# A change to a kernel

A Trainium2 kernel in raw Bass. Each change is traced through the code before it is run; then its result is given, and at the end why.

## The inputs

From the reference program:

~~~python
kernel_name = 'mk_seq_postln_d1_jaxref_r4_f91004'
_drawn_inputs = setup_inputs
def setup_inputs(seed: int=0):
    np.random.seed(seed)
    _w = jnp.asarray
    def _L0_attn_setup():
        import jax, jax.numpy as jnp
        import numpy as np
        B_SZ, L, D, N, R = (2, 512, 512, 128, 128)
        key = jax.random.key(seed)
        ks = jax.random.split(key, 8)
        s = lambda k, shape: jax.random.normal(k, shape, jnp.float32) * 0.02
        return {'x': jax.random.normal(ks[0], (B_SZ, L, D), jnp.float32), 'norm_w': jnp.ones((D,), jnp.float32), 'select_proj_w': s(ks[1], (D, D)), 'select_proj_b': jnp.zeros((D,), jnp.float32), 'select_gate': jnp.ones((D,), jnp.float32), 'x_proj_w': s(ks[2], (R + 2 * N, D)), 'dt_proj_w': s(ks[3], (D, R)), 'dt_proj_b': jnp.zeros((D,), jnp.float32), 'A_log': s(ks[4], (D, N)), 'D_param': jnp.ones((D,), jnp.float32), 'out_proj_w': s(ks[5], (D, D))}
    _L0_attn_in = _L0_attn_setup()
    def _L0_ffn_setup():
        import jax, jax.numpy as jnp
        import numpy as np
        DIM_IN = 512
        DIM_HIDDEN = 2048
        key = jax.random.key(seed)
        k_x, k_g, k_u, k_d = jax.random.split(key, 4)
        s_in = 1.0 / np.sqrt(DIM_IN)
        s_hid = 1.0 / np.sqrt(DIM_HIDDEN)
        x = jax.random.normal(k_x, (4, 512, DIM_IN), dtype=jnp.float32)
        w_gate = jax.random.uniform(k_g, (DIM_HIDDEN, DIM_IN), jnp.float32, -s_in, s_in)
        w_up = jax.random.uniform(k_u, (DIM_HIDDEN, DIM_IN), jnp.float32, -s_in, s_in)
        w_down = jax.random.uniform(k_d, (DIM_IN, DIM_HIDDEN), jnp.float32, -s_hid, s_hid)
        return {'x': x, 'w_gate': w_gate, 'w_up': w_up, 'w_down': w_down}
    _L0_ffn_in = _L0_ffn_setup()
    _d = {'L0_attn_x': _L0_attn_in['x'], 'L0_attn_norm_w': _L0_attn_in['norm_w'], 'L0_attn_select_proj_w': _L0_attn_in['select_proj_w'], 'L0_attn_select_proj_b': _L0_attn_in['select_proj_b'], 'L0_attn_select_gate': _L0_attn_in['select_gate'], 'L0_attn_x_proj_w': _L0_attn_in['x_proj_w'], 'L0_attn_dt_proj_w': _L0_attn_in['dt_proj_w'], 'L0_attn_dt_proj_b': _L0_attn_in['dt_proj_b'], 'L0_attn_A_log': _L0_attn_in['A_log'], 'L0_attn_D_param': _L0_attn_in['D_param'], 'L0_attn_out_proj_w': _L0_attn_in['out_proj_w'], 'L0_ffn_w_gate': _L0_ffn_in['w_gate'], 'L0_ffn_w_up': _L0_ffn_in['w_up'], 'L0_ffn_w_down': _L0_ffn_in['w_down']}
    _x0 = _d['L0_attn_x']
    _d['L0_attn_x'] = jax.random.normal(jax.random.fold_in(jax.random.key(seed), 1), (2, 1024, 512), dtype=_x0.dtype)
    del _x0
    return _d
def setup_inputs(seed=0):
    import zlib
    import numpy as np
    out = dict(_drawn_inputs(seed))
    spreads = {'L0_attn_norm_w': (1.0, 0.2),
     'L0_attn_select_proj_b': (0.0, 0.8),
     'L0_attn_select_gate': (1.0, 0.6),
     'L0_attn_dt_proj_b': (0.0, 0.8),
     'L0_attn_D_param': (1.0, 0.2)}
    factors = {'L0_attn_dt_proj_w': 8.0, 'L0_attn_A_log': 38.692}
    for name, (base, spread) in spreads.items():
        noise = np.random.default_rng([zlib.crc32(name.encode()), seed]).standard_normal(out[name].shape)
        drawn = base * np.exp(spread * noise) if base else spread * noise
        out[name] = jnp.asarray(drawn.astype(out[name].dtype))
    for name, factor in factors.items():
        out[name] = (out[name] * factor).astype(out[name].dtype)
    return out
~~~

## The kernel

This version passes the check below. Parts that the changes do not touch are left out, as marked.

~~~python
from contextlib import ExitStack
import concourse.bass as bass
from concourse import mybir
BATCH, SEQ, D, N, R, HID = 2, 1024, 512, 128, 128, 2048
P = 128
KB = D // P
TB = 128
CHUNKS = SEQ // TB
TC = BATCH * TB
TOK = BATCH * SEQ
HB = HID // P
XP = R + 2 * N
NV = 4
G = 4
GP = P // G
BS = 8
BLOCKS = SEQ // BS
PER_CHUNK = TB // BS
WIN = 2 * GP
WINDOWS = SEQ // WIN
H_RING = 6
U_RING = 5
E_RING = 4
CZ_RING = 3
W_RING = 2
WT = 2 * KB * P
TILES = HB + 2 * KB
SLOTS = 2
HB_RING = 4
TILES_14 = 3
TILES_IN_A = 8
P_SLOT = {2: 1, 5: 2, 8: 3}
EXP_SLOT = {0: 0, 3: 1, 6: 2, 9: 3}
EMPTIED_BY = {"ms": "root", "sel": "gate", "xp": "xpc", "dtp": "pre", "ut": "utc", "yt": "ymc", "outp": "ln1",
              "vt": "vtc", "gu": "act", "down": "dnc", "back": "ln2"}
PARTS = {"sel": 2, "outp": 2, "gu": 2, "down": 4}
AHEAD = ("ms", "sel", "xp", "dtp", "ut")
PIECES = ("xn", "xs", "c1", "c2", "c3", "c4", "xd", "ya", "gm", "gp")
GROUP = 2 * SLOTS
# ... lines 40 to 55 left out
LAST = CHUNKS - 1
UNITS = CHUNKS + 1
def halves(x):
    return (0, 1) if x < LAST else (x - LAST,)
def stages_behind(x):
    both, ws, wide = x < LAST, halves(x), int(x < LAST - 1)
# ... lines 62 to 67 left out
    for w in ws:
        yield from [("yt", w, 2 + wide), ("ymc", w, 2)]
        if x == UNITS - 1:
            for j in range(TILES_IN_A, HB):
                yield "tile", j, 0
        yield from [("outp", 2 * w, 3), ("outp", 2 * w + 1, 3 + wide), ("ln1", w, 2 * w if both else 4)]
    for w in ws:
        yield from [("vt", w, 3), ("vtc", w, 2)]
    first, second = (2, 2 + wide) if both else (0, 2)
# ... lines 77 to 107 left out
        first = stage in EMPTIED_BY and j % PARTS.get(stage, 1) == 0
# ... lines 109 to 134 left out
def build(nc, xT, x_rows, vecs, d_row, sel_wT, xproj_wT, dt_wT, out_wT, A_log, gu_w, down_w, out_rows):
    f32 = mybir.dt.float32
    ALU = mybir.AluOpType
    ACT = mybir.ActivationFunctionType
    ctx = ExitStack()
    with ctx:
        def sb(name, shape):
            return ctx.enter_context(nc.sbuf_tensor(name, shape, f32))
        def ps(name, shape):
            return ctx.enter_context(nc.psum_tensor(name, shape, f32))
        def sem(name):
            return ctx.enter_context(nc.semaphore(name))
        ident = sb("ident", [P, P])
        mean_mat = sb("mean_mat", [P, P])
        spread = sb("spread", [P, GP])
        one = sb("one", [P, 1])
# ... lines 151 to 158 left out
        A = sb("A", [P, KB, N])
# ... lines 160 to 162 left out
        w_out = sb("w_out", [P, KB, D])
        dt = [sb(f"dt{i}", [P, KB, TC]) for i in range(2)]
        BCt = [sb(f"BCt{i}", [P, 2, TC]) for i in range(2)]
        dexp = sb("dexp", [P, E_RING, BATCH * BS, GP])
        a = [sb(f"a{i}", [P, BATCH, BS, D]) for i in range(2)]
        u_bc = sb("u_bc", [P, U_RING, BATCH * D])
        h = sb("h", [P, H_RING, BATCH * D])
        cz = sb("cz", [P, GP * (CZ_RING * BATCH * BS + 1)])
        U = sb("U", [P, KB, TC])
        pre = sb("pre", [P, 2, TC])
        t_both = sb("t_both", [P, 2, 2, TC])
# ... lines 174 to 177 left out
        y_sb = sb("y_sb", [P, 2, D])
# ... lines 179 to 192 left out
        def x_tok(x, w):
            return flat_U[:, 0:D] if x == LAST else x_tok_all[:, w, :]
        def v(x, w):
            return flat_U[:, D:] if x == LAST else v_all[:, w, :]
        def ymodT(x, w):
            return w_dt[:, :] if x == LAST else ymodT_all[:, w, :]
        def squares(x):
            if x == LAST:
                return pre[:, :, :].rearrange("p k t -> p (k t)")
            return gated_all[:, KB:KB + 2, :, :].rearrange("p b w t -> p (b w t)")
        def vT(x):
            if x == LAST:
                return flat_xp[:, 0:D].rearrange("p (k t) -> p k t", k=KB)
            if x > LAST:
                return vT_all[:, :, 1, :]
            return vT_all[:, :, :, :].rearrange("p k w t -> p k (w t)")
        def vT_of(x, w):
            return vT_all[:, :, w, :] if x < LAST else vT(x)
        def hidden(x, blocks):
            if x == LAST:
                return flat_sel.rearrange("p (b t) -> p b t", b=HB)[:, blocks, :]
            if x > LAST:
                return gated_all[:, blocks, 1, :]
            return gated_all[:, :, :, :].rearrange("p b w t -> p b (w t)")[:, blocks, :]
        def columns_of(x):
            return P * len(halves(x))
        def tile_of(x, j):
            if x == LAST:
                return tiles_14[j % TILES_14]
            if x > LAST:
                flat = a[j // TILES_IN_A % 2][:, :, :, :].rearrange("p b t d -> p (b t d)")
                return flat[:, j % TILES_IN_A * WT:(j % TILES_IN_A + 1) * WT]
            return w_ring[:, (TILES * x + j) % W_RING, :]
        def loaded(x, j):
            if x == LAST:
                return d_w14[j % TILES_14], 16 * (j // TILES_14 + 1)
            if x > LAST:
                return d_w15[j % (2 * TILES_IN_A)], 16 * (j // (2 * TILES_IN_A) + 1)
            return d_w[(TILES * x + j) % W_RING], 16 * ((TILES * x + j) // W_RING + 1)
        def window_of(x, w):
            return 2 * min(x, LAST) + w
        banks = ps("banks", [P, 8, D])
        p_ps = banks[:, 0:G, :]
        m_ps = banks[:, G:G + BATCH, :]
        y_ps = banks[:, 6, :]
        work = banks[:, 7, :]
        u_scratch = nc.dram_tensor("u_scratch", [SEQ, BATCH, D], f32, kind="Internal").ap()
# ... lines 240 to 244 left out
        d_u = [sem(f"d_u{i}") for i in range(U_RING)]
        d_w = [sem(f"d_w{i}") for i in range(W_RING)]
        d_w14 = [sem(f"d_w14_{i}") for i in range(TILES_14)]
        d_w15 = [sem(f"d_w15_{i}") for i in range(2 * TILES_IN_A)]
        s_const, s_ident, s_zero, s_spread, s_gates, s_A = (
            sem(s) for s in ("s_const", "s_ident", "s_zero", "s_spread", "s_gates", "s_A"))
        s_work = sem("s_work")
        s_dexp, s_p, s_exp, s_cz, s_m, s_h, s_y, s_ycp = (
            sem(s) for s in ("s_dexp", "s_p", "s_exp", "s_cz", "s_m", "s_h", "s_y", "s_ycp"))
        s_sq, s_xw, s_ms, s_rms, s_xn, s_sel, s_mask, s_xs, s_xp, s_dtp = (
            sem(s) for s in ("s_sq", "s_xw", "s_ms", "s_rms", "s_xn", "s_sel", "s_mask", "s_xs", "s_xp", "s_dtp"))
        s_soft, s_relu, s_c1, s_c2, s_dt, s_u, s_ut = (
            sem(s) for s in ("s_soft", "s_relu", "s_c1", "s_c2", "s_dt", "s_u", "s_ut"))
# ... lines 258 to 274 left out
        first_scan = sum(1 for stage, x, _ in turns if stage in AHEAD and x == 0)
        def bank(stage, x, j):
            turn = turns[stage, x, j]
            if turn < first_scan:
                return banks_before[turn % len(banks_before)]
            if turn >= first_tail:
                return banks_behind[(turn - first_tail) % len(banks_behind)]
            return work
        def free(stage, x, j):
            turn = turns[stage, x, j]
            if turn < first_scan:
                return turn - len(banks_before) + 1
            if turn >= first_tail:
                return max(first_tail, turn - len(banks_behind) + 1)
            return turn
        def emptied(stage, x, j):
            return turns[stage, x, j] + 1
# ... lines 292 to 299 left out
            def x_window(x, w):
                if x == LAST:
                    e.wait_ge(s_ut, BATCH * CHUNKS)
                elif x:
                    e.wait_ge(s_outp, 2 * min(x, LAST) - 1 + w)
                e.dma_start(x_tok(x, w), x_rows[window_of(x, w)]).then_inc(d_xt[w], 16)
# ... lines 306 to 346 left out
        def piece_behind(e, x, stage, j):
# ... lines 348 to 363 left out
            elif stage == "gm":
                e.wait_ge(s_sg, 2 * (n + 1))
                e.tensor_tensor(pair, pair, sg[:, ring, 0:columns_of(x)], ALU.mult).then_inc(s_gm, 1)
            elif stage == "gp":
                e.wait_ge(s_gm, n + 1)
                e.tensor_tensor(pair, pair, up[:, ring, 0:columns_of(x)], ALU.mult).then_inc(s_gated, 1)
        def gpsimd(e):
            e.memset(ident[:, :], 0.0).then_inc(s_ident, 1)
            e.wait_ge(s_ident, 1)
            e.affine_select(out=ident[:, :], in_=ident[:, :], compare_op=ALU.not_equal, fill=1.0, base=0,
                            pattern=[[-1, P]], channel_multiplier=1).then_inc(s_ident, 1)
            e.memset(cz[:, :], 0.0).then_inc(s_zero, 1)
            e.memset(h[:, H_RING - 1, :], 0.0).then_inc(s_zero, 1)
            e.wait_ge(s_ident, 2)
            e.tensor_tensor(spread[:, :], ident[:, 0:GP], ident[:, GP:2 * GP], ALU.add).then_inc(s_spread, 1)
            for g in (2, 3):
                e.wait_ge(s_spread, g - 1)
                e.tensor_tensor(spread[:, :], spread[:, :], ident[:, g * GP:(g + 1) * GP], ALU.add
                                ).then_inc(s_spread, 1)
            e.wait_ge(s_spread, 3)
            def diagonals(k, blk):
                q = KB * blk + k
                if blk % PER_CHUNK == 0:
                    e.wait_ge(s_dt, 2 * (blk // PER_CHUNK) + k // 2 + 1)
                if q >= E_RING:
                    e.wait_ge(s_p, q - E_RING + 1)
                first = BS * (blk % PER_CHUNK)
                steps = dt[blk // PER_CHUNK % 2][:, k, :].rearrange("p (b t) -> p b t", b=BATCH)[:, :, first:first + BS]
                shape = [P, BATCH, BS, GP]
                e.tensor_tensor(dexp[:, q % E_RING, :, :].rearrange("p (b t) j -> p b t j", b=BATCH),
                                spread[:, :].unsqueeze(1).unsqueeze(1).to_broadcast(shape),
                                steps.unsqueeze(3).to_broadcast(shape), ALU.mult).then_inc(s_dexp, 1)
            for blk in range(2):
                for k in range(KB):
                    diagonals(k, blk)
            for t in range(SEQ):
                c, blk, s = t // TB, t // BS, t % BS
                if s % 2 == 0:
                    if blk + 2 < BLOCKS:
                        e.wait_ge(s_m, BATCH * (t + 1))
                        diagonals(s // 2, blk + 2)
                else:
                    for slot in range(SLOTS * (t % TB - 1), SLOTS * (t % TB + 1)):
                        for stage, x, j in plans[c].get(slot, ()):
                            if stage in PIECES:
                                e.wait_ge(s_m, BATCH * (t + 1))
                            piece_before(e, x, stage, j)
                            piece_behind(e, x, stage, j)
        def vector(e):
# ... lines 413 to 418 left out
            e.wait_ge(d_vec, 16)
            e.tensor_scalar(half_gate[:, :], sel_g, 0.5, None, ALU.mult).then_inc(s_gates, 1)
            e.wait_ge(s_gates, 1)
            e.tensor_tensor(half_gate_bias[:, :], half_gate[:, :], sel_b, ALU.mult).then_inc(s_gates, 1)
            for slot in sorted(plans[-1]):
                for stage, x, j in plans[-1][slot]:
                    piece_before(e, x, stage, j)
            e.wait_ge(s_work, first_scan)
            e.wait_ge(s_zero, 2)
            for t in range(SEQ):
                c, blk, s, tl = t // TB, t // BS, t % BS, t % TB
                if s == 0:
                    e.wait_ge(s_exp, KB * (blk + 1))
                for b in range(BATCH):
                    if t:
                        e.wait_ge(s_h, BATCH * (t - 1) + b + 1)
                    e.tensor_tensor(m_ps[:, b, :], a[blk % 2][:, b, s, :],
                                    h[:, (t - 1) % H_RING, b * D:(b + 1) * D], ALU.mult).then_inc(s_m, 1)
                e.wait_ge(d_u[t % U_RING], 16 * (t // U_RING + 1))
                if t >= H_RING:
                    e.wait_ge(s_y, t - H_RING + 1)
                if tl == 0:
                    e.wait_ge(s_work, emptied("xp", c, 0))
                for b in range(BATCH):
                    e.wait_ge(s_m, BATCH * t + b + 1)
                    part = slice(b * D, (b + 1) * D)
                    e.scalar_tensor_tensor(h[:, t % H_RING, part], u_bc[:, t % U_RING, part],
                                           BCt[c % 2][:, 0, b * TB + tl:b * TB + tl + 1], m_ps[:, b, :], ALU.mult, ALU.add
                                           ).then_inc(s_h, 1)
            for slot in sorted(plans[CHUNKS]):
                for stage, x, j in plans[CHUNKS][slot]:
                    piece_behind(e, x, stage, j)
        def scalar(e):
            def log_table():
                e.preload_act_table_set("natural_log_exp_and_others")
            def before(x, stage, j):
                T = dt[x % 2]
# ... lines 456 to 461 left out
                elif stage == "sq":
                    e.wait_ge(d_x, 16 * (x + 1))
                    if x >= 2:
                        e.wait_ge(s_dexp, KB * PER_CHUNK * (x - 1))
                        e.wait_ge(s_u, 2 * (x - 1))
                    e.activation(T[:, :, :], U[:, :, :], ACT.Square).then_inc(s_sq, 1)
                    e.wait_ge(s_sq, x + 1)
                    if x == 0:
                        e.wait_ge(d_vec, 16)
                    for k in range(KB):
                        e.activation(U[:, k, :], U[:, k, :], ACT.Copy, scale=norm_w[:, k:k + 1]).then_inc(s_xw, 1)
                elif stage == "root":
                    log_table()
# ... lines 475 to 477 left out
                    else:
                        e.wait_ge(s_dtp, 2 * x)
                    e.activation(rstd[:, :], bank("ms", x, 0)[:, 0:TC], ACT.Ln, bias=eps_rms[:, :]).then_inc(s_work, 1)
                    e.wait_ge(s_work, emptied("ms", x, 0))
                    e.activation(rstd[:, :], rstd[:, :], ACT.Exp, scale=-0.5).then_inc(s_rms, 1)
                elif stage == "gate":
                    e.wait_ge(s_sel, 2 * x + j + 1)
                    if x == 0 and j == 0:
                        e.wait_ge(s_gates, 2)
                    for k in (2 * j, 2 * j + 1):
                        last = e.activation(T[:, k, :], bank("sel", x, j)[:, k % 2 * TC:(k % 2 + 1) * TC], ACT.Tanh,
                                            bias=half_gate_bias[:, k:k + 1], scale=half_gate[:, k:k + 1])
                    last.then_inc(s_work, 1)
                elif stage == "mask":
                    e.wait_ge(s_work, emptied("sel", x, j))
                    e.activation(T[:, both, :], T[:, both, :], ACT.Identity, bias=half[:, :], scale=0.5
                                 ).then_inc(s_mask, 1)
                elif stage == "xpc":
                    e.wait_ge(s_xp, 3 * x + j + 1)
                    if j < 2:
                        if x >= 2:
                            e.wait_ge(*((s_cz, PER_CHUNK * (x - 1)) if j else (s_h, BATCH * TB * (x - 1))))
                        dst = BCt[x % 2][:, j, :]
                    else:
                        e.wait_ge(s_xn, 2 * (x + 1))
                        dst = xp_out[:, :]
                    e.activation(dst, bank("xp", x, j)[:, 0:TC], ACT.Copy).then_inc(s_work, 1)
                elif stage == "pre":
                    e.wait_ge(s_dtp, 2 * x + j + 1)
                    if 2 * x + j:
                        e.wait_ge(s_dt, 2 * x + j)
                    for i in range(2):
                        last = e.activation(pre[:, i, :], bank("dtp", x, j)[:, i * TC:(i + 1) * TC], ACT.Identity,
                                            bias=dt_b[:, 2 * j + i:2 * j + i + 1])
                    last.then_inc(s_work, 1)
                elif stage == "soft":
                    n = 5 * (2 * x + j)
                    log_table()
                    e.wait_ge(s_work, emptied("dtp", x, j))
                    if 2 * x + j:
                        e.wait_ge(s_c2, 2 * x + j)
# ... lines 519 to 538 left out
            def layer_norm(src, turn, x, w, n):
# ... lines 540 to 553 left out
                e.activation(rows, rows, ACT.Copy, scale=stat[:, 4:5]).then_inc(s_ln, 1)
            def place_free(x, j, ahead):
                gone = j - ahead
                if gone < HB:
                    e.wait_ge(s_gu, HB * x + gone + 1)
                else:
                    e.wait_ge(s_down, 4 * KB * x + 2 * (gone - HB) + 2)
            def behind(x, stage, j):
                if stage == "tile":
# ... lines 563 to 567 left out
                    elif x == LAST:
                        if j == 0:
                            e.wait_ge(s_xp, 3 * CHUNKS)
                        elif j == 1:
                            e.wait_ge(s_dexp, KB * PER_CHUNK * LAST)
                            e.wait_ge(s_u, 2 * LAST)
                        elif j == 2:
                            e.wait_ge(d_us, 16 * BATCH * CHUNKS)
                        else:
                            place_free(x, j, TILES_14)
                    elif j < TILES_IN_A:
                        e.wait_ge(s_m, BATCH * (SEQ - BS))
                    elif j < 2 * TILES_IN_A:
                        e.wait_ge(s_m, BATCH * SEQ)
                    else:
                        place_free(x, j, 2 * TILES_IN_A)
                    src = gu_w[j] if j < HB else down_w[(j - HB) // 2, (j - HB) % 2]
                    e.dma_start(tile_of(x, j), src).then_inc(loaded(x, j)[0], 16)
                elif stage == "ymc":
                    e.wait_ge(s_yt, window_of(x, j) + 1)
                    if x == LAST:
                        e.wait_ge(s_dtp, 2 * CHUNKS)
                    elif x and j == halves(x)[0]:
                        e.wait_ge(s_down, 4 * KB * min(x, LAST))
                    e.activation(ymodT(x, j), bank("yt", x, j), ACT.Copy).then_inc(s_work, 1)
                elif stage == "ln1":
                    e.wait_ge(s_outp, window_of(x, j) + 1)
                    if x == LAST:
                        e.wait_ge(s_dt, 2 * CHUNKS)
                    layer_norm(bank("outp", x, j), emptied("outp", x, j), x, j, norms[stage, x, j])
                elif stage == "vtc":
# ... lines 599 to 605 left out
                elif stage == "act":
# ... lines 607 to 612 left out
                    if x == LAST and j == 0:
                        e.wait_ge(s_sel, 2 * CHUNKS)
                    e.activation(gate, src[:, 0:cols], ACT.Tanh, scale=0.5).then_inc(s_th, 1)
                    e.activation(hidden(x, j), src[:, 0:cols], ACT.Copy)
                    e.activation(up[:, ring, 0:cols], src[:, TC:TC + cols], ACT.Copy).then_inc(s_work, 1)
                    e.wait_ge(s_th, n + 1)
                    e.activation(gate, gate, ACT.Identity, bias=half[:, :], scale=0.5).then_inc(s_sg, 1)
                elif stage == "dnc":
                    e.wait_ge(s_down, 4 * (KB * x + j + 1))
                    e.activation(vT(x)[:, j, :], bank("down", x, j)[:, 0:columns_of(x)], ACT.Copy).then_inc(s_work, 1)
                elif stage == "ln2":
                    e.wait_ge(s_back, window_of(x, j) + 1)
                    layer_norm(bank("back", x, j), emptied("back", x, j), x, j, norms[stage, x, j])
                    e.wait_ge(s_ln, 6 * (norms[stage, x, j] + 1))
                    e.dma_start(out_rows[window_of(x, j)], v(x, j)).then_inc(d_out[j], 16)
            def columns(blk):
                c, first = blk // PER_CHUNK, BS * (blk % PER_CHUNK)
                if blk % PER_CHUNK == 0:
                    e.wait_ge(s_work, emptied("xp", c, 0))
                if blk >= CZ_RING:
                    e.wait_ge(s_y, BS * (blk - CZ_RING + 1))
                width = GP * BATCH * BS
                start = GP - 1 + width * (blk % CZ_RING)
                e.activation(cz[:, start:start + width].rearrange("p (b t z) -> p b t z", b=BATCH, z=GP)[:, :, :, 0],
                             BCt[c % 2][:, 1, :].rearrange("p (b t) -> p b t", b=BATCH)[:, :, first:first + BS], ACT.Copy
                             ).then_inc(s_cz, 1)
            def exponents(blk, k, src):
                e.wait_ge(s_p, KB * blk + k + 1)
                if blk >= 2:
                    e.wait_ge(s_m, BATCH * BS * (blk - 1))
                dst = a[blk % 2][:, :, :, k * P:(k + 1) * P].rearrange("p b t (g j) -> p g (b t) j", g=G)
                e.activation(dst, src.rearrange("p g (r j) -> p g r j", j=GP), ACT.Exp, scale=-1.0
                             ).then_inc(s_exp, 1)
            def window(w):
                e.wait_ge(s_y, WIN * (w + 1))
                if w >= 2:
                    e.wait_ge(s_ya, w - 1)
                e.activation(y_sb[:, w % 2, :], y_ps, ACT.Copy).then_inc(s_ycp, 1)
            log_table()
            for slot in sorted(plans[-1]):
                for stage, x, j in plans[-1][slot]:
                    before(x, stage, j)
                    if stage == "x_in":
                        e.wait_ge(d_alog, 16)
                        e.activation(A[:, :, :], A[:, :, :], ACT.Exp).then_inc(s_A, 1)
            e.wait_ge(s_zero, 1)
            columns(0)
            columns(1)
            for k in range(KB):
                exponents(0, k, (p_ps, banks[:, G:, :])[k % 2])
            for t in range(SEQ):
                c, blk, s = t // TB, t // BS, t % BS
                if t >= WIN and t % WIN == 2:
                    window(t // WIN - 1)
                if s == 5 and blk + 2 < BLOCKS:
                    columns(blk + 2)
                if t == SEQ - BS + 2:
                    for j in range(TILES_IN_A):
                        behind(LAST + 1, "tile", j)
                for i in range(SLOTS):
                    if SLOTS * s + i in EXP_SLOT and blk + 1 < BLOCKS:
                        exponents(blk + 1, EXP_SLOT[SLOTS * s + i], p_ps)
                    for stage, x, j in plans[c].get(SLOTS * (t % TB) + i, ()):
                        behind(x, stage, j)
                        before(x, stage, j)
# ... lines 678 to 681 left out
        def tensor(e):
            def product(dst, pairs):
                for i, (w, x) in enumerate(pairs):
                    last = e.matmul(dst, w, x, start=i == 0, stop=i == len(pairs) - 1)
                return last
            def take(stage, x, j):
                count = free(stage, x, j)
                if count > 0:
                    e.wait_ge(s_work, count)
                return bank(stage, x, j)
            def before(x, stage, j):
                T = dt[x % 2]
                if stage == "ms":
                    dst = take(stage, x, j)
                    if x == 0:
                        e.wait_ge(s_const, 6)
                    e.wait_ge(s_sq, x + 1)
                    product(dst[:, 0:TC], [(mean_mat[:, :], T[:, k, :]) for k in range(KB)]).then_inc(s_ms, 1)
                elif stage == "sel":
                    dst = (bank if j % 2 else take)(stage, x, j // 2)
                    if x == 0 and j == 0:
                        e.wait_ge(d_wsel, 16)
                    e.wait_ge(s_xn, 2 * (x + 1))
                    last = product(dst[:, j % 2 * TC:(j % 2 + 1) * TC],
                                   [(w_sel[:, k, j * P:(j + 1) * P], U[:, k, :]) for k in range(KB)])
                    if j % 2:
                        last.then_inc(s_sel, 1)
                elif stage == "xp":
                    dst = take(stage, x, j)
                    if x == 0 and j == 0:
                        e.wait_ge(d_wxp, 16)
                    e.wait_ge(s_xs, 2 * (x + 1))
                    m = (1, 2, 0)[j]
                    product(dst[:, 0:TC], [(w_xp[:, k, m * P:(m + 1) * P], U[:, k, :]) for k in range(KB)]
                            ).then_inc(s_xp, 1)
                elif stage == "dtp":
                    dst = take(stage, x, j)
                    if x == 0 and j == 0:
                        e.wait_ge(d_wdt, 16)
                    e.wait_ge(s_work, emptied("xp", x, 2))
                    for i in range(2):
                        m = 2 * j + i
                        last = e.matmul(dst[:, i * TC:(i + 1) * TC], w_dt[:, m * P:(m + 1) * P], xp_out[:, :], start=True,
                                        stop=True)
                    last.then_inc(s_dtp, 1)
                elif stage == "ut":
                    dst = take(stage, x, j)
                    if x == 0 and j == 0:
                        e.wait_ge(s_ident, 2)
                    e.wait_ge(s_u, 2 * (x + 1))
                    for k in range(KB):
                        last = e.matmul(dst[:, k * P:(k + 1) * P], U[:, k, j * TB:(j + 1) * TB], ident[:, :], start=True,
                                        stop=True)
                    last.then_inc(s_ut, 1)
            def behind(x, stage, j):
                cols = columns_of(x)
                if stage == "yt":
                    dst = take(stage, x, j)
                    e.wait_ge(s_ya, window_of(x, j) + 1)
                    for k in range(KB):
                        last = e.matmul(dst[:, k * P:(k + 1) * P], v(x, j)[:, k * P:(k + 1) * P], ident[:, :], start=True,
                                        stop=True)
                    last.then_inc(s_yt, 1)
                elif stage == "outp":
                    w, second = j // 2, j % 2
                    dst = (bank if second else take)(stage, x, w)
                    if x == 0 and j == 0:
                        e.wait_ge(d_wout, 16)
                    e.wait_ge(s_work, emptied("yt", x, w))
                    if second:
                        e.wait_ge(d_xt[w], 16 * (min(x, LAST) + 1))
# ... lines 753 to 776 left out
                elif stage == "down":
# ... lines 778 to 780 left out
                    if sub == 0:
                        e.wait_ge(*loaded(x, HB + 2 * m + part))
                    for i in range(HB // 4):
                        hb = part * (HB // 2) + sub * (HB // 4) + i
                        if m == 0:
                            e.wait_ge(s_gated, HB // 2 * x + hb // 2 + 1)
                        last = e.matmul(dst, tile[:, sub * (HB // 4) + i, :], hidden(x, hb), start=hb == 0,
                                        stop=hb == HB - 1)
                    last.then_inc(s_down, 1)
                elif stage == "back":
                    dst = take(stage, x, j)
                    e.wait_ge(s_work, emptied("down", x, KB - 1))
                    e.matmul(dst, ident[:, :], v(x, j), start=True, stop=False)
                    first = P * halves(x).index(j)
                    for k in range(KB):
                        last = e.matmul(dst[:, k * P:(k + 1) * P], vT(x)[:, k, first:first + P], ident[:, :], start=False,
                                        stop=k == KB - 1)
                    last.then_inc(s_back, 1)
            def exponents(blk, k, dst):
                q = KB * blk + k
                if q >= 2:
                    e.wait_ge(s_exp, q - (1 if blk == 0 else 0))
                e.wait_ge(s_dexp, q + 1)
                for g in range(G):
                    rows = slice(g * GP, (g + 1) * GP)
                    last = e.matmul(dst[:, g, :], A[rows, k, :], dexp[rows, q % E_RING, :, :].rearrange("p r j -> p (r j)"),
                                    start=True, stop=True)
                last.then_inc(s_p, 1)
            def y_row(t):
                blk, i = t // BS, t % WIN // 2
                if t % WIN == 0 and t:
                    e.wait_ge(s_ycp, t // WIN)
                e.wait_ge(s_cz, blk + 1)
                e.wait_ge(s_h, BATCH * (t + 1))
                for b in range(BATCH):
                    entry = (blk % CZ_RING * BATCH + b) * BS + t % BS
                    first = GP * entry + GP - 1 - i
                    group = 2 * (t % 2) + b
                    last = e.matmul(y_ps[group * GP:(group + 1) * GP, :], cz[:, first:first + GP],
                                    h[:, t % H_RING, b * D:(b + 1) * D], start=i == 0, stop=i == GP - 1)
                last.then_inc(s_y, 1)
            for slot in sorted(plans[-1]):
                for stage, x, j in plans[-1][slot]:
                    before(x, stage, j)
            e.wait_ge(s_A, 1)
            for k in range(KB):
                if k == 1:
                    e.wait_ge(s_work, first_scan)
                exponents(0, k, (p_ps, banks[:, G:, :])[k % 2])
            exponents(1, 0, p_ps)
            for t in range(SEQ):
                c, blk, s = t // TB, t // BS, t % BS
                for i in range(SLOTS):
                    if SLOTS * s + i in P_SLOT and blk + 1 < BLOCKS:
                        exponents(blk + 1, P_SLOT[SLOTS * s + i], p_ps)
                    if SLOTS * s + i == SLOTS * BS - 1 and blk + 2 < BLOCKS:
                        exponents(blk + 2, 0, p_ps)
                    if i == 0 and t % 2 == 0 and t:
                        y_row(t - 2)
                        y_row(t - 1)
                    for stage, x, j in plans[c].get(SLOTS * (t % TB) + i, ()):
                        behind(x, stage, j)
                        before(x, stage, j)
            y_row(SEQ - 2)
            y_row(SEQ - 1)
            e.wait_ge(s_exp, KB * BLOCKS)
            for slot in sorted(plans[CHUNKS]):
                for stage, x, j in plans[CHUNKS][slot]:
                    behind(x, stage, j)
# ... lines 850 to 855 left out
def kernel(L0_attn_x, L0_attn_norm_w, L0_attn_select_proj_w, L0_attn_select_proj_b, L0_attn_select_gate,
# ... lines 857 to 861 left out
    def T(w):
        return np.ascontiguousarray(np.asarray(w).T)
# ... lines 864 to 884 left out
    args = [nc.dram_tensor(k, a.shape, mybir.dt.from_np(a.dtype), kind="ExternalInput").ap()
            for k, a in arrays.items()]
    out = nc.dram_tensor("out_rows", (WINDOWS, P, D), mybir.dt.float32, kind="ExternalOutput").ap()
    build(nc, *args, out)
    r = run_bass_kernel_spmd(nc, [arrays], core_ids=[0])
    rows = r.results[0]["out_rows"].reshape(WINDOWS, 2, BATCH, GP, D).transpose(2, 0, 3, 1, 4)
    return np.ascontiguousarray(rows).reshape(BATCH, SEQ, D)
~~~

## The check

Each version is built for the chip and then run in the instruction-level simulator with its race detector on. The run must end, and the outputs must be finite and agree with the reference within bounds. A version can fail by a data race, a semaphore race, a deadlock, NaN or inf, wrong values, a read of memory that it has not written, or a refusal by the build. The simulator fills memory that was never written with NaN and refuses most reads of bytes that still belong to an earlier tile.

## Change 1, to the kernel above

~~~diff
--- before.py
+++ after.py
@@ -13,9 +13,14 @@
 NV = 4
 G = 4
 GP = P // G
-BS = 8
+BS = 4
+PAIR = 2
+COLS = BATCH * BS * GP
 BLOCKS = SEQ // BS
+TILES_P = KB // PAIR * BLOCKS
 PER_CHUNK = TB // BS
+A_RING = 4
+CS = 8
 WIN = 2 * GP
 WINDOWS = SEQ // WIN
 H_RING = 6
@@ -28,9 +33,12 @@
 SLOTS = 2
 HB_RING = 4
 TILES_14 = 3
-TILES_IN_A = 8
-P_SLOT = {2: 1, 5: 2, 8: 3}
-EXP_SLOT = {0: 0, 3: 1, 6: 2, 9: 3}
+TILES_IN_A = 16
+def exp_slot(q):
+    return max(4 * q - 8 * (A_RING - 1), 2 * (q - 2))
+EXP_AT = {exp_slot(q): q for q in range(2, TILES_P)}
+P_AT = {exp_slot(q) - (2 if exp_slot(q) > 2 * (q - 2) else 0): q for q in range(2, TILES_P)}
+DEXP_AHEAD = 8
 EMPTIED_BY = {"ms": "root", "sel": "gate", "xp": "xpc", "dtp": "pre", "ut": "utc", "yt": "ymc", "outp": "ln1",
               "vt": "vtc", "gu": "act", "down": "dnc", "back": "ln2"}
 PARTS = {"sel": 2, "outp": 2, "gu": 2, "down": 4}
@@ -68,7 +76,7 @@
     for w in ws:
         yield from [("yt", w, 2 + wide), ("ymc", w, 2)]
         if x == UNITS - 1:
-            for j in range(TILES_IN_A, HB):
+            for j in range(TILES_IN_A - TILES_IN_A // A_RING, HB):
                 yield "tile", j, 0
         yield from [("outp", 2 * w, 3), ("outp", 2 * w + 1, 3 + wide), ("ln1", w, 2 * w if both else 4)]
     for w in ws:
@@ -163,11 +171,11 @@
         w_out = sb("w_out", [P, KB, D])
         dt = [sb(f"dt{i}", [P, KB, TC]) for i in range(2)]
         BCt = [sb(f"BCt{i}", [P, 2, TC]) for i in range(2)]
-        dexp = sb("dexp", [P, E_RING, BATCH * BS, GP])
-        a = [sb(f"a{i}", [P, BATCH, BS, D]) for i in range(2)]
+        dexp = sb("dexp", [P, E_RING, PAIR * BATCH, BS, GP])
+        a = sb("a", [P, A_RING, BATCH, BS, D])
         u_bc = sb("u_bc", [P, U_RING, BATCH * D])
         h = sb("h", [P, H_RING, BATCH * D])
-        cz = sb("cz", [P, GP * (CZ_RING * BATCH * BS + 1)])
+        cz = sb("cz", [P, GP * (CZ_RING * BATCH * CS + 1)])
         U = sb("U", [P, KB, TC])
         pre = sb("pre", [P, 2, TC])
         t_both = sb("t_both", [P, 2, 2, TC])
@@ -220,14 +228,14 @@
             if x == LAST:
                 return tiles_14[j % TILES_14]
             if x > LAST:
-                flat = a[j // TILES_IN_A % 2][:, :, :, :].rearrange("p b t d -> p (b t d)")
+                flat = a[:, :, :, :, :].rearrange("p i b t d -> p (i b t d)")
                 return flat[:, j % TILES_IN_A * WT:(j % TILES_IN_A + 1) * WT]
             return w_ring[:, (TILES * x + j) % W_RING, :]
         def loaded(x, j):
             if x == LAST:
                 return d_w14[j % TILES_14], 16 * (j // TILES_14 + 1)
             if x > LAST:
-                return d_w15[j % (2 * TILES_IN_A)], 16 * (j // (2 * TILES_IN_A) + 1)
+                return d_w15[j % TILES_IN_A], 16 * (j // TILES_IN_A + 1)
             return d_w[(TILES * x + j) % W_RING], 16 * ((TILES * x + j) // W_RING + 1)
         def window_of(x, w):
             return 2 * min(x, LAST) + w
@@ -245,7 +253,7 @@
         d_u = [sem(f"d_u{i}") for i in range(U_RING)]
         d_w = [sem(f"d_w{i}") for i in range(W_RING)]
         d_w14 = [sem(f"d_w14_{i}") for i in range(TILES_14)]
-        d_w15 = [sem(f"d_w15_{i}") for i in range(2 * TILES_IN_A)]
+        d_w15 = [sem(f"d_w15_{i}") for i in range(TILES_IN_A)]
         s_const, s_ident, s_zero, s_spread, s_gates, s_A = (
             sem(s) for s in ("s_const", "s_ident", "s_zero", "s_spread", "s_gates", "s_A"))
         s_work = sem("s_work")
@@ -381,27 +389,27 @@
                 e.tensor_tensor(spread[:, :], spread[:, :], ident[:, g * GP:(g + 1) * GP], ALU.add
                                 ).then_inc(s_spread, 1)
             e.wait_ge(s_spread, 3)
-            def diagonals(k, blk):
-                q = KB * blk + k
+            def diagonals(q):
+                blk, half_d = q // 2, q % 2
+                c, first = blk // PER_CHUNK, BS * (blk % PER_CHUNK)
                 if blk % PER_CHUNK == 0:
-                    e.wait_ge(s_dt, 2 * (blk // PER_CHUNK) + k // 2 + 1)
+                    e.wait_ge(s_dt, 2 * c + half_d + 1)
                 if q >= E_RING:
                     e.wait_ge(s_p, q - E_RING + 1)
-                first = BS * (blk % PER_CHUNK)
-                steps = dt[blk // PER_CHUNK % 2][:, k, :].rearrange("p (b t) -> p b t", b=BATCH)[:, :, first:first + BS]
-                shape = [P, BATCH, BS, GP]
-                e.tensor_tensor(dexp[:, q % E_RING, :, :].rearrange("p (b t) j -> p b t j", b=BATCH),
+                by_step = dt[c % 2][:, PAIR * half_d:PAIR * (half_d + 1), :].rearrange("p k (b t) -> p (k b) t", b=BATCH)
+                shape = [P, PAIR * BATCH, BS, GP]
+                e.tensor_tensor(dexp[:, q % E_RING, :, :, :],
                                 spread[:, :].unsqueeze(1).unsqueeze(1).to_broadcast(shape),
-                                steps.unsqueeze(3).to_broadcast(shape), ALU.mult).then_inc(s_dexp, 1)
-            for blk in range(2):
-                for k in range(KB):
-                    diagonals(k, blk)
+                                by_step[:, :, first:first + BS].unsqueeze(3).to_broadcast(shape), ALU.mult
+                                ).then_inc(s_dexp, 1)
+            for q in range(DEXP_AHEAD):
+                diagonals(q)
             for t in range(SEQ):
-                c, blk, s = t // TB, t // BS, t % BS
-                if s % 2 == 0:
-                    if blk + 2 < BLOCKS:
+                c = t // TB
+                if t % 2 == 0:
+                    if t // 2 + DEXP_AHEAD < TILES_P:
                         e.wait_ge(s_m, BATCH * (t + 1))
-                        diagonals(s // 2, blk + 2)
+                        diagonals(t // 2 + DEXP_AHEAD)
                 else:
                     for slot in range(SLOTS * (t % TB - 1), SLOTS * (t % TB + 1)):
                         for stage, x, j in plans[c].get(slot, ()):
@@ -428,11 +436,11 @@
             for t in range(SEQ):
                 c, blk, s, tl = t // TB, t // BS, t % BS, t % TB
                 if s == 0:
-                    e.wait_ge(s_exp, KB * (blk + 1))
+                    e.wait_ge(s_exp, 2 * (blk + 1))
                 for b in range(BATCH):
                     if t:
                         e.wait_ge(s_h, BATCH * (t - 1) + b + 1)
-                    e.tensor_tensor(m_ps[:, b, :], a[blk % 2][:, b, s, :],
+                    e.tensor_tensor(m_ps[:, b, :], a[:, blk % A_RING, b, s, :],
                                     h[:, (t - 1) % H_RING, b * D:(b + 1) * D], ALU.mult).then_inc(s_m, 1)
                 e.wait_ge(d_u[t % U_RING], 16 * (t // U_RING + 1))
                 if t >= H_RING:
@@ -462,7 +470,7 @@
                 elif stage == "sq":
                     e.wait_ge(d_x, 16 * (x + 1))
                     if x >= 2:
-                        e.wait_ge(s_dexp, KB * PER_CHUNK * (x - 1))
+                        e.wait_ge(s_dexp, 2 * PER_CHUNK * (x - 1))
                         e.wait_ge(s_u, 2 * (x - 1))
                     e.activation(T[:, :, :], U[:, :, :], ACT.Square).then_inc(s_sq, 1)
                     e.wait_ge(s_sq, x + 1)
@@ -496,7 +504,7 @@
                     e.wait_ge(s_xp, 3 * x + j + 1)
                     if j < 2:
                         if x >= 2:
-                            e.wait_ge(*((s_cz, PER_CHUNK * (x - 1)) if j else (s_h, BATCH * TB * (x - 1))))
+                            e.wait_ge(*((s_cz, TB // CS * (x - 1)) if j else (s_h, BATCH * TB * (x - 1))))
                         dst = BCt[x % 2][:, j, :]
                     else:
                         e.wait_ge(s_xn, 2 * (x + 1))
@@ -569,18 +577,16 @@
                         if j == 0:
                             e.wait_ge(s_xp, 3 * CHUNKS)
                         elif j == 1:
-                            e.wait_ge(s_dexp, KB * PER_CHUNK * LAST)
+                            e.wait_ge(s_dexp, 2 * PER_CHUNK * LAST)
                             e.wait_ge(s_u, 2 * LAST)
                         elif j == 2:
                             e.wait_ge(d_us, 16 * BATCH * CHUNKS)
                         else:
                             place_free(x, j, TILES_14)
                     elif j < TILES_IN_A:
-                        e.wait_ge(s_m, BATCH * (SEQ - BS))
-                    elif j < 2 * TILES_IN_A:
-                        e.wait_ge(s_m, BATCH * SEQ)
+                        e.wait_ge(s_m, BATCH * BS * (BLOCKS - A_RING + j // (TILES_IN_A // A_RING) + 1))
                     else:
-                        place_free(x, j, 2 * TILES_IN_A)
+                        place_free(x, j, TILES_IN_A)
                     src = gu_w[j] if j < HB else down_w[(j - HB) // 2, (j - HB) % 2]
                     e.dma_start(tile_of(x, j), src).then_inc(loaded(x, j)[0], 16)
                 elif stage == "ymc":
@@ -626,23 +632,24 @@
                     e.wait_ge(s_ln, 6 * (norms[stage, x, j] + 1))
                     e.dma_start(out_rows[window_of(x, j)], v(x, j)).then_inc(d_out[j], 16)
             def columns(blk):
-                c, first = blk // PER_CHUNK, BS * (blk % PER_CHUNK)
-                if blk % PER_CHUNK == 0:
+                c, first = CS * blk // TB, CS * blk % TB
+                if first == 0:
                     e.wait_ge(s_work, emptied("xp", c, 0))
                 if blk >= CZ_RING:
-                    e.wait_ge(s_y, BS * (blk - CZ_RING + 1))
-                width = GP * BATCH * BS
+                    e.wait_ge(s_y, CS * (blk - CZ_RING + 1))
+                width = GP * BATCH * CS
                 start = GP - 1 + width * (blk % CZ_RING)
                 e.activation(cz[:, start:start + width].rearrange("p (b t z) -> p b t z", b=BATCH, z=GP)[:, :, :, 0],
-                             BCt[c % 2][:, 1, :].rearrange("p (b t) -> p b t", b=BATCH)[:, :, first:first + BS], ACT.Copy
+                             BCt[c % 2][:, 1, :].rearrange("p (b t) -> p b t", b=BATCH)[:, :, first:first + CS], ACT.Copy
                              ).then_inc(s_cz, 1)
-            def exponents(blk, k, src):
-                e.wait_ge(s_p, KB * blk + k + 1)
-                if blk >= 2:
-                    e.wait_ge(s_m, BATCH * BS * (blk - 1))
-                dst = a[blk % 2][:, :, :, k * P:(k + 1) * P].rearrange("p b t (g j) -> p g (b t) j", g=G)
-                e.activation(dst, src.rearrange("p g (r j) -> p g r j", j=GP), ACT.Exp, scale=-1.0
-                             ).then_inc(s_exp, 1)
+            def exponents(q, src):
+                blk = q // 2
+                e.wait_ge(s_p, q + 1)
+                if blk >= A_RING:
+                    e.wait_ge(s_m, BATCH * BS * (blk - A_RING + 1))
+                dst = a[:, blk % A_RING, :, :, q % 2 * PAIR * P:(q % 2 + 1) * PAIR * P]
+                e.activation(dst.rearrange("p b t (x j) -> p x (b t) j", j=GP),
+                             src.rearrange("p g (x r j) -> p (g x) r j", x=2, j=GP), ACT.Exp, scale=-1.0).then_inc(s_exp, 1)
             def window(w):
                 e.wait_ge(s_y, WIN * (w + 1))
                 if w >= 2:
@@ -658,20 +665,21 @@
             e.wait_ge(s_zero, 1)
             columns(0)
             columns(1)
-            for k in range(KB):
-                exponents(0, k, (p_ps, banks[:, G:, :])[k % 2])
+            for q in range(2):
+                exponents(q, (p_ps, banks[:, G:, :])[q])
             for t in range(SEQ):
-                c, blk, s = t // TB, t // BS, t % BS
+                c = t // TB
                 if t >= WIN and t % WIN == 2:
                     window(t // WIN - 1)
-                if s == 5 and blk + 2 < BLOCKS:
-                    columns(blk + 2)
-                if t == SEQ - BS + 2:
-                    for j in range(TILES_IN_A):
-                        behind(LAST + 1, "tile", j)
+                if t % CS == 5 and t // CS + 2 < SEQ // CS:
+                    columns(t // CS + 2)
+                if t % BS == 1 and t > SEQ - BS * A_RING + BS:
+                    gone = t // BS - (BLOCKS - A_RING) - 1
+                    for j in range(TILES_IN_A // A_RING):
+                        behind(LAST + 1, "tile", gone * (TILES_IN_A // A_RING) + j)
                 for i in range(SLOTS):
-                    if SLOTS * s + i in EXP_SLOT and blk + 1 < BLOCKS:
-                        exponents(blk + 1, EXP_SLOT[SLOTS * s + i], p_ps)
+                    if SLOTS * t + i in EXP_AT:
+                        exponents(EXP_AT[SLOTS * t + i], p_ps)
                     for stage, x, j in plans[c].get(SLOTS * (t % TB) + i, ()):
                         behind(x, stage, j)
                         before(x, stage, j)
@@ -796,24 +804,27 @@
                         last = e.matmul(dst[:, k * P:(k + 1) * P], vT(x)[:, k, first:first + P], ident[:, :], start=False,
                                         stop=k == KB - 1)
                     last.then_inc(s_back, 1)
-            def exponents(blk, k, dst):
-                q = KB * blk + k
+            def exponents(q, dst):
                 if q >= 2:
-                    e.wait_ge(s_exp, q - (1 if blk == 0 else 0))
+                    e.wait_ge(s_exp, q if q > 2 else 1)
                 e.wait_ge(s_dexp, q + 1)
-                for g in range(G):
-                    rows = slice(g * GP, (g + 1) * GP)
-                    last = e.matmul(dst[:, g, :], A[rows, k, :], dexp[rows, q % E_RING, :, :].rearrange("p r j -> p (r j)"),
-                                    start=True, stop=True)
+                flat = dst.rearrange("p g j -> p (g j)")
+                for wave in range(PAIR):
+                    for i, g in ((0, wave), (0, wave + 2), (1, 1 - wave), (1, 3 - wave)):
+                        rows = slice(g * GP, (g + 1) * GP)
+                        lays = dexp[rows, q % E_RING, BATCH * i:BATCH * (i + 1), :, :].rearrange("p b t j -> p (b t j)")
+                        place = COLS * (G * i + g)
+                        last = e.matmul(flat[:, place:place + COLS], A[rows, q % 2 * PAIR + i, :], lays, start=True,
+                                        stop=True)
                 last.then_inc(s_p, 1)
             def y_row(t):
-                blk, i = t // BS, t % WIN // 2
+                blk, i = t // CS, t % WIN // 2
                 if t % WIN == 0 and t:
                     e.wait_ge(s_ycp, t // WIN)
                 e.wait_ge(s_cz, blk + 1)
                 e.wait_ge(s_h, BATCH * (t + 1))
                 for b in range(BATCH):
-                    entry = (blk % CZ_RING * BATCH + b) * BS + t % BS
+                    entry = (blk % CZ_RING * BATCH + b) * CS + t % CS
                     first = GP * entry + GP - 1 - i
                     group = 2 * (t % 2) + b
                     last = e.matmul(y_ps[group * GP:(group + 1) * GP, :], cz[:, first:first + GP],
@@ -823,18 +834,14 @@
                 for stage, x, j in plans[-1][slot]:
                     before(x, stage, j)
             e.wait_ge(s_A, 1)
-            for k in range(KB):
-                if k == 1:
-                    e.wait_ge(s_work, first_scan)
-                exponents(0, k, (p_ps, banks[:, G:, :])[k % 2])
-            exponents(1, 0, p_ps)
+            exponents(0, p_ps)
+            e.wait_ge(s_work, first_scan)
+            exponents(1, banks[:, G:, :])
             for t in range(SEQ):
-                c, blk, s = t // TB, t // BS, t % BS
+                c = t // TB
                 for i in range(SLOTS):
-                    if SLOTS * s + i in P_SLOT and blk + 1 < BLOCKS:
-                        exponents(blk + 1, P_SLOT[SLOTS * s + i], p_ps)
-                    if SLOTS * s + i == SLOTS * BS - 1 and blk + 2 < BLOCKS:
-                        exponents(blk + 2, 0, p_ps)
+                    if SLOTS * t + i in P_AT:
+                        exponents(P_AT[SLOTS * t + i], p_ps)
                     if i == 0 and t % 2 == 0 and t:
                         y_row(t - 2)
                         y_row(t - 1)
@@ -843,7 +850,7 @@
                         before(x, stage, j)
             y_row(SEQ - 2)
             y_row(SEQ - 1)
-            e.wait_ge(s_exp, KB * BLOCKS)
+            e.wait_ge(s_exp, TILES_P)
             for slot in sorted(plans[CHUNKS]):
                 for stage, x, j in plans[CHUNKS][slot]:
                     behind(x, stage, j)
~~~

### Trace

1. Hunks, in order.
- Constants: BS 8→4, PAIR=2, COLS=256, A_RING=4, CS=8; BLOCKS=256, PER_CHUNK=32, TILES_P=512. TILES_IN_A becomes 16. EXP_AT and P_AT replace the slot tables; DEXP_AHEAD=8.
- stages_behind: tail tile list starts at 12.
- SBUF: dexp, a and cz reshaped.
- tile_of, loaded, d_w15: one flat `a` with 16 tiles.
- gpsimd: diagonals(q) covers two k blocks (s_dt, s_p, s_dexp).
- vector: s_exp count and the `a` index.
- scalar: sq, xpc and tile waits, columns, exponents, tail loads.
- tensor: exponents on half banks, y_row with CS, prologue, loop, final wait.

2. Space. dexp holds 4·4·4·32 = 2048 floats, against 4·16·32 = 2048 before. `a` holds 4·2·4·512 = 16384, against 2·(2·8·512) = 16384. cz has BATCH·CS = 16 as before. There is no growth.

3. Slot tables. exp_slot(2)=max(-16,0)=0, exp_slot(3)=2, exp_slot(10)=16, exp_slot(11)=20, exp_slot(12)=24, exp_slot(511)=2020. P_AT keys are 0,2,…,16, then 18, 22, …, 2018. No key repeats, and all lie below 2048, so with q=0,1 in the prologue every q runs once on each engine.

4. diagonals shapes. `by_step` merges k (stride 256) and b (stride 128, 2 entries), which is legal: [P,4,256/2], sliced to [P,4,4], broadcast over 32. The output is [P,4,4,32]. All operands have three free dims in SBUF, which GpSimd can read. Entry 2i+b holds k=2·half+i, batch b.

5. Matmuls. `place = COLS * (G * i + g)` puts i=0 at 0,256,512,768 (banks 0,0,1,1) and i=1 at 1024…1792 (banks 2,2,3,3). N is 256, within one bank. The moving slice `BATCH * i:BATCH * (i + 1)` is contiguous, 2·4·32=256. A is read at k=2·(q%2)+i.

6. Two row tiles share a bank: can they write it at once? The Trainium skill forbids that for different row tiles. The issue order is (row, bank): (0,0),(2,1),(1,2),(3,3),(1,0),(3,1),(0,2),(2,3). The fifth, row 1 into bank 0, must follow the third, also on row 1; the skill states that matmuls start and complete in program order, so the first (row 0, bank 0) ended no later than the third. The sixth is held by the fourth likewise, and the last two follow those. Every matmul has start and stop set, so clearing written bits for the bank destroys no partial sum. The order `for i, g in ((0, wave), (0, wave + 2), (1, 1 - wave), (1, 3 - wave))` closes it.

7. Exponent layout. The source is "p g (x r j) -> p (g x) r j" with x=2, r=8: block 4i+g, rows (b t), j. The destination column is (q%2)·256+(4i+g)·32+j, which equals d = k·128+g·32+j. b stride 2048 and t stride 512 with 4 steps merge. Three free dims on both sides. Values match the old meaning.

8. PSUM reuse. q=0 uses banks 0–3, q=1 banks 4–7. q=2 waits s_exp≥1, which covers its own banks; q=3 waits 3, q=511 waits 511. Vector's first m_ps write waits `s_exp, 2 * (blk + 1)` = 2, so q=1 has been read. y_row(0) waits s_h≥2, after vector.

9. Is bank 7 safe? Formerly tensor reached s_exp≥4 before the loop. Now slot 0 ensures only 1, and `take` for turn first_scan adds nothing. The first such turn is x=1's "ms" if the stages keep their dependency order; it waits `e.wait_ge(s_sq, x + 1)`. If that sq is in chunk 0's plan, scalar issues it after exponents(1), and ScalarE is strict FIFO. By slot 2 tensor waits s_exp≥3 anyway. The exact slots are in the omitted timetable; the printed dependency orders this unless x=1's sq were placed in plans[-1].

10. `a` ring. exponents(8) (block 4) waits s_m≥8, steps 0–3; its slot 12 is scalar step 6. q=10 waits 16 at step 8, steps 0–7. A middle even q runs at step 2q-12 and waits vector steps through 2q-13; q=511 waits 8·252=2016, step 1007, at step 1010. Vector at those steps needs only exponents already issued. No cycle, and no slot is overwritten early.

11. dexp ring and start-up. gpsimd's prologue runs q=0…7; q=7 waits s_p≥4, so tensor's exponents(3) at slot 2. That needs scalar's exponents(2) at slot 0 and s_dexp≥4, already produced. Then diagonals(8) waits s_m≥2 and s_p≥5, exponents(4) at slot 4. Could tensor or scalar in slots 0–3 wait on a gpsimd piece of those slots? The x=1 chain opens with x_in, sq, ms and root before a piece is consumed, so that is improbable; the slots are not printed. In steady state diagonals(q) runs at t=2q-16, waits for exponents(q-4), due at tensor step 2q-21, and is used at step 2q-13. This order is acyclic.

12. dt readiness. The first diagonal of chunk c still falls at t=128c-16, but the second half is now needed at 128c-14 instead of 128c-12. If the piece giving `s_dt` its second count sat in gpsimd's odd step 128c-13, gpsimd would wait for itself. u needs dt, then transposes, a DRAM round trip and loads before the chunk begins, so dt very likely comes earlier. The slot is in the omitted timetable, so this remains open but small.

13. Reuse waits. There are 64 diagonals a chunk; sq waits 64(x-1), and LAST's tile 64·7: both exact. columns(blk) remains per eight steps; 16 a chunk equals `TB // CS`. y_row uses CS consistently in `blk`, `entry` and `t % CS`.

14. Tail. One ring slot is 4096 floats = four tiles of 1024. Loads at t=1013, 1017, 1021 give gone=0,1,2, tiles 0–11; tile 0 waits 8·253=2024, i.e. through step 1011, block 252, ring slot 0. Tiles 12–15 come from `range(TILES_IN_A - TILES_IN_A // A_RING, HB)` and wait 2048. Tiles 16–23 use `place_free(x, j, TILES_IN_A)`, lag 16 as before. The last exponents ran at step 1010 and vector read them, so no write remains. d_w15 has 16 semaphores, counts 16 and 32.

15. Final wait `s_exp, TILES_P` = 512 equals the number of exponents. Omitted lines in before, vector and sync may use BS or `a`; nothing printed shows a stale use.

16. Weighing: counts, layouts and rings agree. The riskiest new access is two row tiles per PSUM bank, closed by the wave order; the remaining risk is a self-wait on s_dt or at start-up, dependent on unseen slots. The forecast is a pass.

Verdict before the run: it passes the check (chance of passing: 83 in 100).

### Result

The version failed with a data race.

~~~text
PsumBankConflict: PSUM bank conflict (core 0): PE WRITE(banks) and the earlier PE WRITE(banks) both use PSUM bank 0, partitions 0-31, and nothing orders them: the earlier instruction is PE instruction #45 and engine PE is only synchronized with PE instructions through #36. PSUM collision: two Tensor Engine matmuls from different row tiles (stationary operands at SBUF partitions 0 and 32, tiling mode 32x128) write the same PSUM bank quadrant (partitions 0-127 and 0-127) without ordering. The PE array runs different row tiles of one tiling mode concurrently; on trn2 this is NRT error 1004 (PSUM_COLLISION) at 4 or more fp32 columns per matmul and silently wrong sums at 1-2 columns.
Prior Instruction I-19723 :  PE Matmult wait:S[s_dexp]>=1 out=[dt.float32@banks_set:[[4096, 128], [1, 256]]] in=[dt.float32@dexp_set:[[2048, 32], [1, 256]], dt.float32@A_set:[[512, 32], [1, 128]]] start_tensor_calc=True stop_tensor_calc=True tile_size=(32, 128) tile_position=(0, 0) 
Current Instruction I-19727 :  PE Matmult out=[dt.float32@banks_set+256:[[4096, 128], [1, 256]]] in=[dt.float32@dexp_set+65536:[[2048, 32], [1, 256]], dt.float32@A_set+16384:[[512, 32], [1, 128]]] start_tensor_calc=True stop_tensor_calc=True tile_size=(32, 128) tile_position=(32, 0) 
~~~

## Trying a fix

The current write, at banks+256 with A at 16384 = 32·512, is row tile 1 with i=0, the fifth matmul of `exponents`; the prior one, at banks+0 with `s_dexp` at 1, is row tile 0, the first matmul of q=0. Both are in bank 0 because change 1 packs two g per bank through `place = COLS * (G * i + g)`; formerly each g had its own bank. Step 6 rests on completion order and same-row succession, but the message reports no ordering across row tiles: synchronization reaches #36, while the prior write is #45. The same pairing recurs in banks 1 to 3 and for every q. A repair can make the second wave wait for the first to complete. Giving each g a bank would break the merged `(g x)` order of the single activation, so a wait is smaller.

~~~diff
--- before.py
+++ after.py
@@ -258,4 +258,5 @@
             sem(s) for s in ("s_const", "s_ident", "s_zero", "s_spread", "s_gates", "s_A"))
         s_work = sem("s_work")
+        s_wave = sem("s_wave")
         s_dexp, s_p, s_exp, s_cz, s_m, s_h, s_y, s_ycp = (
             sem(s) for s in ("s_dexp", "s_p", "s_exp", "s_cz", "s_m", "s_h", "s_y", "s_ycp"))
@@ -811,4 +812,7 @@
                 flat = dst.rearrange("p g j -> p (g j)")
                 for wave in range(PAIR):
+                    if wave:
+                        last.then_inc(s_wave, 1)
+                        e.wait_ge(s_wave, q + 1)
                     for i, g in ((0, wave), (0, wave + 2), (1, 1 - wave), (1, 3 - wave)):
                         rows = slice(g * GP, (g + 1) * GP)
~~~

The fourth matmul now increments `s_wave`, and the fifth starts only after that completion, so all four banks are handed over in order. Inside a wave, rows and banks are distinct. Successive q on shared banks are already separated by `s_exp`. q rises by one per call, so `q + 1` is the exact count, and the wait depends only on earlier tensor work. One semaphore is added. The unseen timetable's start-up and `s_dt` order remain the main risk. Chance of passing: 82 in 100.

The patched version passed the check.

The pass confirms that this one wait removes the conflict and brings no deadlock; the patched version was not run on a chip. The patch cures the fault and keeps the tile of two k blocks and its single activation. It gives up the overlap of the two waves: each matmul of the second waits for the whole first. The `s_dt` and start-up risks named in the forecast rested on left-out lines and did not show.

## Why change 1 failed

The deciding rule is in the Trainium skill's PSUM notes: matmuls from different row tiles may not write one PSUM bank at the same time, and software has to synchronize them. Before the change `dst[:, g, :]` gave each row tile a bank of its own, so its four matmuls needed no wait between them.

On a chip (not run): the hazard is real and measured at 4 or more columns, and the message names error 1004. Whether the three matmuls issued between would keep this pair apart is not settled.

The trace in hindsight. Step 6 reached the place, named the rule and both matmuls, then closed it: "the skill states that matmuls start and complete in program order, so the first (row 0, bank 0) ended no later than the third". The unsupported link is that the fifth "must follow the third, also on row 1": ending in order does not mean that the fifth starts after the third has ended. The Trainium skill's TensorE notes say that one matmul's drain overlaps the next one's fill, and that matmuls on different row groups start about 4 ns apart. So in-order issue and completion did not establish the required ordering, and "closes it" was too strong.

The bank list of step 5, 0,0,1,1 and 2,2,3,3, was right and already showed a pair of row tiles per bank. No wait stood inside the wave loop; the patched version puts one between the waves. Step 16 repeated the closure among its grounds for a pass. The counts in steps 3, 10, 13 and 14 hold on recount.

To carry over. When matmuls from different row tiles of one tiling mode are repacked so that their outputs share a PSUM bank and a 32-partition quadrant, look for a wait or an explicit drain that orders those writes; the check does not accept queue order or interleaving in its place.
